# First version of the fused gated cross-attention and mixture-of-experts block, software-pipelined over eight chunks with hand-written semaphores

A Trainium2 kernel in raw Bass, reviewed for correctness before it was run.

## The reference

~~~python
import numpy as np
import jax
import jax.numpy as jnp
def _softmax(x, axis=-1):
    return jax.nn.softmax(x, axis=axis)
def _gelu(x):
    return jax.nn.gelu(x, approximate=True)
def _silu(x):
    return jax.nn.silu(x)
def _sigmoid(x):
    return jax.nn.sigmoid(x)
def _layernorm(x, axis=-1, eps=1e-05):
    m = jnp.mean(x, axis=axis, keepdims=True)
    v = jnp.var(x, axis=axis, keepdims=True)
    return (x - m) / jnp.sqrt(v + eps)
def _scatter_add(tgt, idx, src, axis=0):
    return tgt.at[idx].add(src)
def _segment_sum(src, seg, n):
    return jax.ops.segment_sum(src, seg, n)
kernel_name = 'mk_flamingo_gated_d1_seqx_r8_f64d92'
def setup_inputs(seed: int=0):
    np.random.seed(seed)
    _w = jnp.asarray
    def _rec_inputs():
        import jax
        import jax.numpy as jnp
        _rk = jax.random.key(seed)
        x = 7.22e-05 + 1 * jax.random.normal(jax.random.fold_in(_rk, 1), (32, 128, 128), jnp.float32)
        _lenS = 128 - jax.random.randint(jax.random.fold_in(_rk, 7), (32,), 0, max(1, 128 // 4) + 1, jnp.int32)
        _lenS2 = 128 - jax.random.randint(jax.random.fold_in(_rk, 8), (32,), 0, max(1, 128 // 4) + 1, jnp.int32)
        itok_S_0_31 = jax.random.randint(jax.random.fold_in(_rk, 11), (128,), 0, 32, jnp.int32)
        _ctx_1024P = jax.random.normal(jax.random.fold_in(_rk, 12), (32, 16, 128), jnp.float32)
        _ctx_1024c = jax.random.dirichlet(jax.random.fold_in(_rk, 512), 0.3 * jnp.ones((16,), jnp.float32), (32, 128))
        _ctx_1024t = jnp.einsum('bsk,bkd->bsd', _ctx_1024c, _ctx_1024P)
        _ctx_1024t = _ctx_1024t * jax.lax.rsqrt(jnp.mean(jnp.square(_ctx_1024t)) + 1e-12) * 0.953939
        ctx_1024 = 0.000121155 + 1.00018 * (_ctx_1024t + 0.3 * jax.random.normal(jax.random.fold_in(_rk, 612), (32, 128, 128), jnp.float32))
        _g = jax.random.normal(jax.random.fold_in(_rk, 9001), (2, 1), jnp.float32)
        _g = jnp.sign(_g) * jnp.maximum(jnp.abs(_g), 1.0) + (_g == 0) * 1.0
        g_xattn = _g[0]
        g_ffn = _g[1]
        return (x, itok_S_0_31, ctx_1024, g_xattn, g_ffn)
    x, itok_S_0_31, ctx_1024, g_xattn, g_ffn = _rec_inputs()
    def _L0_xattn_setup():
        import jax, jax.numpy as jnp
        import numpy as np
        NUM_LAYERS = 32
        IN_SIZE = 128
        OUT_SIZE = 128
        B, S = (32, 32)
        key = jax.random.key(seed)
        k1, k2, k3 = jax.random.split(key, 3)
        x = jax.random.normal(k1, (B, S, IN_SIZE), dtype=jnp.float32)
        layer_idx = jax.random.randint(k2, (S,), 0, NUM_LAYERS, dtype=jnp.int32)
        weight = jax.random.normal(k3, (NUM_LAYERS, OUT_SIZE, IN_SIZE), dtype=jnp.float32)
        return {'x': x, 'layer_idx': layer_idx, 'weight': weight}
    _L0_xattn_all = _L0_xattn_setup()
    _L0_xattn_in = {k: v for k, v in _L0_xattn_all.items() if k in ()}
    del _L0_xattn_all
    def _L0_ffn_setup():
        import jax, jax.numpy as jnp
        import numpy as np
        B, L, D = (2, 256, 128)
        E = 15
        H = D * 1
        K = 3
        T = 1.0
        key = jax.random.key(seed)
        ks = jax.random.split(key, 12)
        s = 0.02
        return {'x': jax.random.normal(ks[0], (B, L, D), dtype=jnp.float32), 'router_W': jax.random.normal(ks[1], (D, E), dtype=jnp.float32) * s, 'router_b': jnp.zeros((E,), dtype=jnp.float32), 'sW1': jax.random.normal(ks[2], (D, H), dtype=jnp.float32) * s, 'sb1': jnp.zeros((H,), dtype=jnp.float32), 'sW2': jax.random.normal(ks[3], (H, D), dtype=jnp.float32) * s, 'sb2': jnp.zeros((D,), dtype=jnp.float32), 'eW1': jax.random.normal(ks[4], (E, D, H), dtype=jnp.float32) * s, 'eb1': jnp.zeros((E, H), dtype=jnp.float32), 'eW2': jax.random.normal(ks[5], (E, H, D), dtype=jnp.float32) * s, 'eb2': jnp.zeros((E, D), dtype=jnp.float32)}
    _L0_ffn_all = _L0_ffn_setup()
    _L0_ffn_in = {k: v for k, v in _L0_ffn_all.items() if k in ('router_W', 'router_b', 'sW1', 'sb1', 'sW2', 'sb2', 'eW1', 'eb1', 'eW2', 'eb2')}
    del _L0_ffn_all
    return {'x': x, 'itok_S_0_31': itok_S_0_31, 'ctx_1024': ctx_1024, 'g_xattn': g_xattn, 'g_ffn': g_ffn, 'L0_ffn_router_W': _L0_ffn_in['router_W'], 'L0_ffn_router_b': _L0_ffn_in['router_b'], 'L0_ffn_sW1': _L0_ffn_in['sW1'], 'L0_ffn_sb1': _L0_ffn_in['sb1'], 'L0_ffn_sW2': _L0_ffn_in['sW2'], 'L0_ffn_sb2': _L0_ffn_in['sb2'], 'L0_ffn_eW1': _L0_ffn_in['eW1'], 'L0_ffn_eb1': _L0_ffn_in['eb1'], 'L0_ffn_eW2': _L0_ffn_in['eW2'], 'L0_ffn_eb2': _L0_ffn_in['eb2']}
def reference(x, itok_S_0_31, ctx_1024, g_xattn, g_ffn, L0_ffn_router_W, L0_ffn_router_b, L0_ffn_sW1, L0_ffn_sb1, L0_ffn_sW2, L0_ffn_sb2, L0_ffn_eW1, L0_ffn_eb1, L0_ffn_eW2, L0_ffn_eb2):
    import jax
    import jax.numpy as jnp
    def _L0_xattn_ref(x, layer_idx, weight):
        import jax, jax.numpy as jnp
        import numpy as np
        NUM_LAYERS = 32
        IN_SIZE = 128
        OUT_SIZE = 128
        B, S = (32, 32)
        w = weight[layer_idx]
        return jnp.einsum('bsd,sod->bso', x, w)
    def _L0_ffn_ref(x, router_W, router_b, sW1, sb1, sW2, sb2, eW1, eb1, eW2, eb2):
        import jax, jax.numpy as jnp
        import numpy as np
        B, L, D = (2, 256, 128)
        E = 15
        H = D * 1
        K = 3
        T = 1.0
        b, l, d = x.shape
        n = b * l
        xt = x.reshape(n, d)
        shared = jax.nn.relu(xt @ sW1 + sb1) @ sW2 + sb2
        logits = xt @ router_W + router_b
        probs = jax.nn.softmax(logits / T, axis=-1)
        top_p, top_i = jax.lax.top_k(probs, K)
        cw = jnp.zeros((n, E), dtype=probs.dtype)
        cw = cw.at[jnp.arange(n)[:, None], top_i].set(top_p)
        h = jax.nn.relu(jnp.einsum('nd,edh->neh', xt, eW1) + eb1)
        ye = jnp.einsum('neh,ehd->ned', h, eW2) + eb2
        routed = jnp.einsum('ned,ne->nd', ye, cw)
        return (shared + routed).reshape(b, l, d)
    x = x + jnp.tanh(g_xattn[0]) * _L0_xattn_ref(_layernorm(x, axis=-1), itok_S_0_31, ctx_1024)
    x = x + jnp.tanh(g_ffn[0]) * _L0_ffn_ref(_layernorm(x, axis=-1), L0_ffn_router_W, L0_ffn_router_b, L0_ffn_sW1, L0_ffn_sb1, L0_ffn_sW2, L0_ffn_sb2, L0_ffn_eW1, L0_ffn_eb1, L0_ffn_eW2, L0_ffn_eb2)
    return x
_drawn_inputs = setup_inputs
def setup_inputs(seed=0):
    import zlib
    import numpy as np
    out = dict(_drawn_inputs(seed))
    spreads = {'L0_ffn_router_b': (0.0, 0.8),
     'L0_ffn_sb1': (0.0, 0.8),
     'L0_ffn_sb2': (0.0, 0.661),
     'L0_ffn_eb1': (0.0, 0.8),
     'L0_ffn_eb2': (0.0, 0.8)}
    factors = {'L0_ffn_router_W': 8.0,
     'L0_ffn_sW1': 8.0,
     'L0_ffn_sW2': 8.0,
     'L0_ffn_eW1': 8.0,
     'L0_ffn_eW2': 8.0}
    for name, (base, spread) in spreads.items():
        noise = np.random.default_rng([zlib.crc32(name.encode()), seed]).standard_normal(out[name].shape)
        drawn = base * np.exp(spread * noise) if base else spread * noise
        out[name] = jnp.asarray(drawn.astype(out[name].dtype))
    for name, factor in factors.items():
        out[name] = (out[name] * factor).astype(out[name].dtype)
    return out
~~~

## The kernel

A first version; none has passed the check yet.

The kernel handles the 128 positions in eight chunks of 16 positions by 32 batch rows. It overlaps the sixteen expert products of one chunk with the norms, cross product, router and gates of the next and with the output of the previous one. Expert products run as three float32r matmuls on high and low parts. The first-layer bias is folded into a max against its negative plus one closing matmul with offset rows, and gates reach all partitions through a DRAM scratch. Each engine writes its schedule as two peeled ends around a `Fori` of three trips, with waits computed from the chunk pair `(k, r)`.

~~~python
import numpy as np
import concourse.bass as bass
from concourse import mybir
from contextlib import ExitStack
F32 = mybir.dt.float32
F32R = mybir.dt.float32r
I32 = mybir.dt.int32
ALU = mybir.AluOpType
ACT = mybir.ActivationFunctionType
AX = mybir.AxisListType
EPS = 1e-5
TOPK = 3
def count(chunk, per, plus=0):
    k, r = chunk
    return k * (2 * per) + (r * per + plus)
def count_slot(chunk, per):
    k, r = chunk
    return k * per + ((r // 2 + 1) * per)
def held(eng, name, value):
    if isinstance(value, int):
        return value
    reg = eng.alloc_register(name)
    eng.reg_mov(reg, value)
    return reg
def before(chunk, n=1):
    return (chunk[0], chunk[1] - n)
def after(chunk):
    return (chunk[0], chunk[1] + 1)
def gated_moe_block(nc, x, itok, ctx_w, g_xattn, g_ffn, router_W, router_b, sW1, sb1, sW2, sb2,
                    eW1, eb1, eW2, eb2, out):
    NB, S, D = x.shape
    NMAT = ctx_w.shape[0]
    E = router_W.shape[1]
    NE = E + 1
    Q = 4
    TI = 4
    CS = Q * TI
    C = CS * NB
    NCHUNK = S // CS
    P = 128
    H = sW1.shape[1]
    assert D == P and H == P and NB == 32 and NCHUNK % 2 == 0
    NZ = 4
    NT = 4
    LAG = 3
    CG = 4
    GROUP = [range(0, 3), range(3, 7), range(7, 11), range(11, 15)]
    PADK = TOPK + 5
    EW = E + 5
    POOL_LO = [u for u in range(NE) if u % 3 != 1]
    DVE_LO = [u for u in range(NE) if u % 3 == 1]
    def lo_count(chunk, u, mine):
        return count(chunk, len(mine), len([v for v in mine if v <= u]))
    ctx = ExitStack()
    with ctx:
        def sb(name, shape, dt=F32):
            return ctx.enter_context(nc.sbuf_tensor(name, shape, dt))
        def ps(name, shape):
            return ctx.enter_context(nc.psum_tensor(name, shape, F32))
        def sem(name):
            return ctx.enter_context(nc.semaphore(name))
        scratch = nc.dram_tensor("gates_scratch", (NCHUNK, E, C), F32, kind="Internal").ap()
        ident = sb("ident", [P, P])
        ctxT = sb("ctxT", [P, NMAT, P])
        W1h, W1l = sb("W1h", [P, NE, H], F32R), sb("W1l", [P, NE, H], F32R)
        W2h, W2l = sb("W2h", [P, NE, D], F32R), sb("W2l", [P, NE, D], F32R)
        W2n = sb("W2n", [P, NE, D])
        rWh, rWl = sb("rWh", [P, NE], F32R), sb("rWl", [P, NE], F32R)
        rW = sb("rW", [P, NE])
        rb = sb("rb", [P, E])
        idx_raw, idx_neg, idx = sb("idx_raw", [1, S], I32), sb("idx_neg", [1, S], I32), sb("idx", [1, S], I32)
        gates_in, tg = sb("gates_in", [P, 2]), sb("tg", [P, 2])
        b1rows, b2rows, offrows = sb("b1rows", [NE, H]), sb("b2rows", [NE, D]), sb("offrows", [NE, D])
        b1T, nb1T, offT = sb("b1T", [P, NE]), sb("nb1T", [P, NE]), sb("offT", [P, NE])
        xin = [sb(f"xin{p}", [P, TI, D]) for p in range(2)]
        x1 = [sb(f"x1_{p}", [P, TI, D]) for p in range(2)]
        xn = sb("xn", [P, TI, D])
        xn2 = sb("xn2", [P, TI, D])
        xnT = sb("xnT", [P, TI, P])
        Wg = [sb(f"Wg{p}", [P, CS, P]) for p in range(2)]
        x2h = [sb(f"x2h{p}", [P, C], F32R) for p in range(2)]
        x2l = [sb(f"x2l{p}", [P, C], F32R) for p in range(2)]
        stats = sb("stats", [P, TI, 6])
        mv = sb("mv", [P, TI, 2])
        veps, rstd, mhalf = sb("veps", [P, TI]), sb("rstd", [P, TI]), sb("mhalf", [P, TI])
        lg = sb("lg", [P, TI, E])
        ex = sb("ex", [P, TI, E])
        mx, sm, rs = sb("mx", [P, TI]), sb("sm", [P, TI]), sb("rs", [P, TI])
        pr = sb("pr", [P, TI, EW])
        rest = sb("rest", [P, TI, EW])
        top = sb("top", [P, TI, 8])
        cw = sb("cw", [P, TI, NE])
        cwT = [sb(f"cwT{p}", [NE, C]) for p in range(2)]
        cwB = [sb(f"cwB{p}", [P, E, C]) for p in range(2)]
        t = [sb(f"t{n}", [P, C]) for n in range(NT)]
        th = [sb(f"th{n}", [P, C], F32R) for n in range(NT)]
        tl = [sb(f"tl{n}", [P, C], F32R) for n in range(NT)]
        ysb = sb("ysb", [P, C])
        ob = [sb(f"ob{p}", [P, TI, D]) for p in range(2)]
        early = cwB[1][:, :, :].rearrange("p e c -> p (e c)")
        ctxn = early[:, 0:NMAT * P].rearrange("p (m d) -> p m d", m=NMAT)
        W1n = early[:, NMAT * P:NMAT * P + NE * H].rearrange("p (e h) -> p e h", e=NE)
        z = [ps(f"z{n}", [P, C]) for n in range(NZ)]
        y = ps("y", [P, C])
        tp = ps("tp", [P, C])
        att = ps("att", [P, C])
        misc = ps("misc", [P, C])
        s_idx, s_gate, s_bias, s_w1, s_w2, s_rw = (sem(n) for n in
            ("idx_loaded", "g_loaded", "bias_loaded", "W1_loaded", "W2_loaded", "router_loaded"))
        s_ctx = [sem(f"ctx_loaded{n}") for n in range(2)]
        s_x = [sem(f"x_loaded{p}") for p in range(2)]
        s_wg = [sem(f"gathered{p}") for p in range(2)]
        s_scr = sem("gates_written")
        s_cwb = [[sem(f"gates_spread{p}_{g}") for g in range(CG)] for p in range(2)]
        s_out = [sem(f"out_stored{p}") for p in range(2)]
        s_ident, s_idv, s_idxok, s_rwpad, s_tg = (sem(n) for n in
            ("ident_made", "idx_step", "idx_ready", "router_padded", "tanh_ready"))
        s_ctp, s_ctev = sem("ctx_transposed"), sem("ctx_copied")
        s_b1T, s_b1c, s_off, s_offc, s_offT, s_offr = (sem(n) for n in
            ("b1_transposed", "b1_copied", "off_summed", "off_copied", "off_transposed", "off_ready"))
        s_whi, s_wlo, s_wrest = sem("W_hi_made"), sem("W_lo_made"), sem("rW_split")
        s_fill, s_mh = sem("fillers_set"), sem("minus_half_set")
        s_bn, s_ag, s_ve, s_rs1, s_xn = (sem(n) for n in
            ("ln1_stats", "ln1_meanvar", "ln1_var_eps", "ln1_rstd", "ln1_done"))
        s_bn2, s_ag2, s_ve2, s_rs2, s_xn2 = (sem(n) for n in
            ("ln2_stats", "ln2_meanvar", "ln2_var_eps", "ln2_rstd", "ln2_done"))
        s_t1, s_e1, s_att, s_x1, s_t2, s_x2h, s_x2l = (sem(n) for n in
            ("xn_transposed", "xnT_copied", "att_done", "x1_ready", "xn2_transposed", "x2_hi", "x2_lo"))
        s_lg, s_lb, s_mx, s_sub, s_exp, s_sm, s_rc, s_pr, s_top, s_low, s_mr, s_cw = (sem(n) for n in
            ("logits", "logits_biased", "logit_max", "logits_shifted", "exps", "exp_sum", "exp_sum_inv",
             "probs", "top8", "top3", "top_removed", "gates"))
        s_t3, s_cwT = sem("gates_transposed"), sem("gatesT_copied")
        s_z, s_a, s_hi, s_loP, s_loD, s_h2 = (sem(n) for n in
            ("z_done", "t_ready", "t_hi", "t_lo_pool", "t_lo_vector", "y_added"))
        s_y, s_ys, s_t4, s_fin = (sem(n) for n in ("y_done", "y_copied", "y_transposed", "out_ready"))
        block = ctx.enter_context(nc.Block())
        INNER = NCHUNK // 2 - 1
        @block.sync
        def _(sp):
            def load_x(c):
                k, r = c
                if r >= 2:
                    sp.wait_ge(s_x1, count(before(c, 2), 1, 1))
                for q in range(Q):
                    rows = x[:, bass.ds(k * (2 * CS) + (r * CS + TI * q), TI), :]
                    sp.dma_start(xin[r % 2][32 * q:32 * q + 32, :, :].rearrange("p i d -> p (i d)"),
                                 rows.rearrange("b i d -> b (i d)")).then_inc(s_x[r % 2], 16)
            def gather(c):
                k, r = c
                at = [sp.value_load(idx[0:1, bass.ds(k * (2 * CS) + (r * CS + n), 1)],
                                    min_val=0, max_val=NMAT - 1) for n in range(CS)]
                if r >= 2:
                    sp.wait_ge(s_att, count(before(c, 2), 1, 1))
                if r == 0:
                    sp.wait_ge(s_ctev, NMAT // TI)
                for n in range(CS):
                    sp.dma_start(Wg[r % 2][:, n, :],
                                 ctxT[:, bass.ds(at[n], 1), :].rearrange("p a o -> p (a o)"))\
                      .then_inc(s_wg[r % 2], 16)
            def spread_gates(c):
                k, r = c
                used = held(sp, f"used{r}", count(before(c, 1), NE)) if r >= 2 else 0
                written = held(sp, f"written{r}", count(c, 16, 16))
                sp.wait_ge(s_cwT, count(c, 1, 1))
                sp.dma_start(scratch[bass.ds(k * 2 + r, 1), :, :].rearrange("a e c -> (a e) c"),
                             cwT[r % 2][0:E, :]).then_inc(s_scr, 16)
                if r >= 2:
                    sp.wait_ge(s_a, used)
                elif r == 1:
                    sp.wait_ge(s_wlo, 4)
                    sp.wait_ge(s_ctp, NMAT // TI)
                sp.wait_ge(s_scr, written)
                for g, es in enumerate(GROUP):
                    src = scratch[bass.ds(k * 2 + r, 1), es[0]:es[-1] + 1, :].rearrange("a e c -> (a e c)")
                    sp.dma_start(cwB[r % 2][:, es[0]:es[-1] + 1, :].rearrange("p e c -> p (e c)"),
                                 src.partition_broadcast(P)).then_inc(s_cwb[r % 2][g], 16)
            def store(c):
                k, r = c
                sp.wait_ge(s_fin, count(c, 1, 1))
                for q in range(Q):
                    rows = out[:, bass.ds(k * (2 * CS) + (r * CS + TI * q), TI), :]
                    sp.dma_start(rows.rearrange("b i d -> b (i d)"),
                                 ob[r % 2][32 * q:32 * q + 32, :, :].rearrange("p i d -> p (i d)"))\
                      .then_inc(s_out[r % 2], 16)
            sp.dma_start(idx_raw[:, :], itok.rearrange("(a n) -> a n", a=1)).then_inc(s_idx, 16)
            load_x((0, 0))
            half = NMAT // 2
            for n in range(2):
                sp.dma_start(ctxn[:, n * half:(n + 1) * half, :],
                             ctx_w[n * half:(n + 1) * half].rearrange("m o d -> o m d")).then_inc(s_ctx[n], 16)
            sp.dma_start(W1n[:, 0, :], sW1).then_inc(s_w1, 16)
            sp.dma_start(W1n[:, 1:NE, :], eW1.rearrange("e d h -> d e h")).then_inc(s_w1, 16)
            sp.dma_start(W2n[:, 0, :], sW2).then_inc(s_w2, 16)
            sp.dma_start(W2n[:, 1:NE, :], eW2.rearrange("e h d -> h e d")).then_inc(s_w2, 16)
            sp.wait_ge(s_idxok, 1)
            gather((0, 0))
            spread_gates((0, 0))
            load_x((0, 1))
            gather((0, 1))
            spread_gates((0, 1))
            with sp.Fori(0, INNER) as k:
                for r in (1, 2):
                    load_x((k, r + 1))
                    gather((k, r + 1))
                    store((k, r - 1))
                    spread_gates((k, r + 1))
            store((INNER, 0))
            store((INNER, 1))
            for p in range(2):
                sp.wait_ge(s_out[p], 16 * Q * (NCHUNK // 2))
        @block.gpsimd
        def _(pool):
            pool.memset(ident[:, :], 0.0).then_inc(s_ident, 1)
            pool.wait_ge(s_ident, 1)
            pool.affine_select(out=ident[:, :], in_=ident[:, :], compare_op=ALU.not_equal, fill=1.0,
                               base=0, pattern=[[-1, P]], channel_multiplier=1).then_inc(s_ident, 1)
            pool.memset(cw[:, :, E:NE], 1.0).then_inc(s_fill, 1)
            pool.memset(pr[:, :, E:EW], -1.0).then_inc(s_fill, 1)
            pool.memset(mhalf[:, :], -0.5).then_inc(s_mh, 1)
            pool.wait_ge(s_mh, 1)
            def rsqrt(c, ve, rsd):
                pool.wait_ge(ve, count(c, 1, 1))
                pool.tensor_tensor(rstd[:, :], veps[:, :], mhalf[:, :], ALU.pow).then_inc(rsd, 1)
            rsqrt((0, 0), s_ve, s_rs1)
            half = NE // 2
            for n, (raw, hi, lo) in enumerate(((W1n, W1h, W1l), (W2n, W2h, W2l))):
                for m in range(2):
                    pool.wait_ge(s_whi, 2 * n + m + 1)
                    sl = slice(m * half, (m + 1) * half)
                    pool.tensor_tensor(lo[:, sl, :], raw[:, sl, :], hi[:, sl, :].bitcast(F32),
                                       ALU.subtract).then_inc(s_wlo, 1)
            rsqrt((0, 0), s_ve2, s_rs2)
            def experts(c, front=True):
                for u in range(NE):
                    if front and u == 0:
                        rsqrt(after(c), s_ve, s_rs1)
                    if front and u == 4:
                        rsqrt(after(c), s_ve2, s_rs2)
                    if u not in POOL_LO:
                        continue
                    n = u % NT
                    pool.wait_ge(s_hi, count(c, NE, u + 1))
                    if c[1] > 0 or u >= NT:
                        pool.wait_ge(s_h2, count(c, NE, u + 1 - NT))
                    pool.tensor_tensor(tl[n][:, :], t[n][:, :], th[n][:, :].bitcast(F32),
                                       ALU.subtract).then_inc(s_loP, 1)
            experts((0, 0))
            with pool.Fori(0, INNER) as k:
                for r in (1, 2):
                    experts((k, r))
            experts((INNER, 1), False)
        @block.tensor
        def _(pe):
            def product(ps_out, wh, wl, xh, xl, start, stop, inc=None):
                nc.tensor.matmul(ps_out, wh, xh, start=start, stop=False)
                nc.tensor.matmul(ps_out, wh, xl, start=False, stop=False)
                return nc.tensor.matmul(ps_out, wl, xh, start=False, stop=stop)
            def transpose_xn(c):
                if c[1] > 0:
                    pe.wait_ge(s_cwT, count(c, 1))
                pe.wait_ge(s_xn, count(c, 1, 1))
                for i in range(TI):
                    mm = nc.tensor.transpose(tp[:, i * P:(i + 1) * P], xn[:, i, :], ident[:, :])
                mm.then_inc(s_t1, 1)
            def cross(c):
                pe.wait_ge(s_e1, count(c, 1, 1))
                pe.wait_ge(s_wg[c[1] % 2], count_slot(c, 16 * CS))
                if c[1] > 0:
                    pe.wait_ge(s_x1, count(c, 1))
                for i in range(TI):
                    for q in range(Q):
                        mm = nc.tensor.matmul(att[32 * q:32 * q + 32, i * D:(i + 1) * D],
                                              xnT[:, i, 32 * q:32 * q + 32], Wg[c[1] % 2][:, TI * q + i, :],
                                              start=True, stop=True)
                mm.then_inc(s_att, 1)
            def transpose_xn2(c):
                pe.wait_ge(s_xn2, count(c, 1, 1))
                for i in range(TI):
                    mm = nc.tensor.transpose(tp[:, i * P:(i + 1) * P], xn2[:, i, :], ident[:, :])
                mm.then_inc(s_t2, 1)
            def router(c):
                p = c[1] % 2
                pe.wait_ge(s_x2h, count(c, 1, 1))
                pe.wait_ge(s_x2l, count(c, 1, 1))
                if c[1] == 0:
                    pe.wait_ge(s_wrest, 2)
                if c[1] > 1:
                    pe.wait_ge(s_fin, count(before(c), 1))
                for i in range(TI):
                    sl = slice(i * P, (i + 1) * P)
                    mm = product(misc[:, i * NE:(i + 1) * NE], x2h[p][:, sl], x2l[p][:, sl],
                                 rWh[:, :], rWl[:, :], True, True)
                mm.then_inc(s_lg, 1)
            def transpose_gates(c):
                pe.wait_ge(s_cw, count(c, 1, 1))
                for i in range(TI):
                    mm = nc.tensor.transpose(tp[0:NE, i * P:(i + 1) * P], cw[:, i, :], ident[:, :])
                mm.then_inc(s_t3, 1)
            def first(c, u):
                p = c[1] % 2
                if u == 0:
                    pe.wait_ge(s_x2l, count(c, 1, 1))
                if c[1] > 0 or u >= NZ:
                    pe.wait_ge(s_a, count(c, NE, u + 1 - NZ))
                product(z[u % NZ][:, :], W1h[:, u, :], W1l[:, u, :], x2h[p][:, :], x2l[p][:, :],
                        True, True).then_inc(s_z, 1)
            def second(c, u):
                n = u % NT
                if u == 0 and c[1] > 0:
                    pe.wait_ge(s_ys, count(c, 1))
                pe.wait_ge(s_hi, count(c, NE, u + 1))
                if u in POOL_LO:
                    pe.wait_ge(s_loP, lo_count(c, u, POOL_LO))
                else:
                    pe.wait_ge(s_loD, lo_count(c, u, DVE_LO))
                product(y[:, :], W2h[:, u, :], W2l[:, u, :], th[n][:, :], tl[n][:, :],
                        u == 0, False).then_inc(s_h2, 1)
            def finish_y(c):
                nc.tensor.matmul(y[:, :], offrows[:, :], cwT[c[1] % 2][:, :], start=False, stop=True)\
                  .then_inc(s_y, 1)
            def transpose_y(c, logits_of):
                pe.wait_ge(s_ys, count(c, 1, 1))
                pe.wait_ge(s_lb, count(logits_of, 1, 1))
                for i in range(TI):
                    mm = nc.tensor.transpose(misc[:, i * P:(i + 1) * P], ysb[:, i * P:(i + 1) * P], ident[:, :])
                mm.then_inc(s_t4, 1)
            pe.wait_ge(s_ident, 2)
            transpose_xn((0, 0))
            for m in range(NMAT // TI):
                if m * TI % (NMAT // 2) == 0:
                    pe.wait_ge(s_ctx[m * TI // (NMAT // 2)], 16)
                if m >= NZ:
                    pe.wait_ge(s_ctev, m + 1 - NZ)
                for i in range(TI):
                    mm = nc.tensor.transpose(z[m % NZ][:, i * P:(i + 1) * P], ctxn[:, m * TI + i, :], ident[:, :])
                mm.then_inc(s_ctp, 1)
            pe.wait_ge(s_bias, 64)
            nc.tensor.transpose(misc[:, 0:NE], b1rows[:, :], ident[0:NE, 0:NE]).then_inc(s_b1T, 1)
            cross((0, 0))
            pe.wait_ge(s_b1c, 2)
            pe.wait_ge(s_w2, 32)
            for e in range(NE):
                mm = nc.tensor.matmul(misc[:, e:e + 1], W2n[:, (e + 1) % NE, :], b1T[:, e:e + 1], start=True, stop=True)
            mm.then_inc(s_off, 1)
            transpose_xn2((0, 0))
            pe.wait_ge(s_offc, 1)
            nc.tensor.transpose(misc[0:NE, P:2 * P], offT[:, :], ident[:, :]).then_inc(s_offT, 1)
            pe.wait_ge(s_offr, 1)
            router((0, 0))
            pe.wait_ge(s_ctev, NMAT // TI)
            pe.wait_ge(s_wlo, 4)
            def experts(c, front, prev=True):
                for u in range(NE):
                    first(c, u)
                    if u == 0 and not prev:
                        transpose_gates(c)
                    if u >= LAG:
                        second(c, u - LAG)
                    elif prev:
                        second(before(c), NE + u - LAG)
                    if u == LAG - 1 and prev:
                        finish_y(before(c))
                    if front:
                        if u == 1:
                            transpose_xn(after(c))
                        if u == 3:
                            cross(after(c))
                        if u == 7:
                            transpose_xn2(after(c))
                        if u == 8:
                            router(after(c))
                        if u == 11:
                            transpose_gates(after(c))
                    if u == 5 and prev:
                        transpose_y(before(c), c)
            experts((0, 0), True, prev=False)
            with pe.Fori(0, INNER) as k:
                for r in (1, 2):
                    experts((k, r), True)
            experts((INNER, 1), False)
            for u in range(NE - LAG, NE):
                second((INNER, 1), u)
            finish_y((INNER, 1))
            transpose_y((INNER, 1), (INNER, 1))
        @block.scalar
        def _(act):
            act.dma_start(gates_in[:, 0:1], g_xattn.partition_broadcast(P)).then_inc(s_gate, 16)
            act.dma_start(gates_in[:, 1:2], g_ffn.partition_broadcast(P)).then_inc(s_gate, 16)
            act.dma_start(b1rows[0:E, :], eb1).then_inc(s_bias, 16)
            act.dma_start(b1rows[E:NE, :], sb1.rearrange("(a n) -> a n", a=1)).then_inc(s_bias, 16)
            act.dma_start(b2rows[0:E, :], eb2).then_inc(s_bias, 16)
            act.dma_start(b2rows[E:NE, :], sb2.rearrange("(a n) -> a n", a=1)).then_inc(s_bias, 16)
            act.dma_start(rW[:, 0:E], router_W).then_inc(s_rw, 16)
            act.dma_start(rb[:, :], router_b.partition_broadcast(P)).then_inc(s_rw, 16)
            def copy_xnT(c):
                act.wait_ge(s_t1, count(c, 1, 1))
                if c[1] > 0:
                    act.wait_ge(s_att, count(c, 1))
                nc.scalar.activation(xnT[:, :, :].rearrange("p i t -> p (i t)"), tp[:, :], ACT.Copy).then_inc(s_e1, 1)
            def hi_x2(c):
                act.wait_ge(s_t2, count(c, 1, 1))
                if c[1] > 1:
                    act.wait_ge(s_z, count(before(c), NE))
                nc.scalar.activation(x2h[c[1] % 2][:, :], tp[:, :], ACT.Copy).then_inc(s_x2h, 1)
            def exps(c):
                act.wait_ge(s_sub, count(c, 1, 1))
                nc.scalar.activation(ex[:, :, :].rearrange("p i e -> p (i e)"),
                                     lg[:, :, :].rearrange("p i e -> p (i e)"), ACT.Exp).then_inc(s_exp, 1)
            def copy_gates(c):
                act.wait_ge(s_t3, count(c, 1, 1))
                if c[1] > 1:
                    act.wait_ge(s_y, count(before(c), 1))
                    act.wait_ge(s_scr, count(before(c), 16))
                nc.scalar.activation(cwT[c[1] % 2][:, :], tp[0:NE, :], ACT.Copy).then_inc(s_cwT, 1)
            def copy_y(c):
                act.wait_ge(s_y, count(c, 1, 1))
                if c[1] > 0:
                    act.wait_ge(s_t4, count(c, 1))
                nc.scalar.activation(ysb[:, :], y[:, :], ACT.Copy).then_inc(s_ys, 1)
            def experts(c, front, prev=True):
                for u in range(NE):
                    n = u % NT
                    act.wait_ge(s_a, count(c, NE, u + 1))
                    if c[1] > 0 or u >= NT:
                        act.wait_ge(s_h2, count(c, NE, u + 1 - NT))
                    nc.scalar.activation(th[n][:, :], t[n][:, :], ACT.Copy).then_inc(s_hi, 1)
                    if u == 0 and not prev:
                        copy_gates(c)
                    if front:
                        if u == 1:
                            copy_xnT(after(c))
                        if u == 6:
                            hi_x2(after(c))
                        if u == 8:
                            exps(after(c))
                        if u == 10:
                            copy_gates(after(c))
                    if u == LAG - 1 and prev:
                        copy_y(before(c))
            act.wait_ge(s_gate, 32)
            nc.scalar.activation(tg[:, :], gates_in[:, :], ACT.Tanh).then_inc(s_tg, 1)
            copy_xnT((0, 0))
            for m in range(0, NMAT // TI):
                act.wait_ge(s_ctp, m + 1)
                nc.scalar.activation(ctxT[:, m * TI:(m + 1) * TI, :].rearrange("p m o -> p (m o)"), z[m % NZ][:, :],
                                     ACT.Copy).then_inc(s_ctev, 1)
            half = NE // 2
            for n, (raw, hi, s) in enumerate(((W1n, W1h, s_w1), (W2n, W2h, s_w2))):
                act.wait_ge(s, 32)
                for m in range(2):
                    sl = slice(m * half, (m + 1) * half)
                    nc.scalar.activation(hi[:, sl, :].rearrange("p e h -> p (e h)"),
                                         raw[:, sl, :].rearrange("p e h -> p (e h)"), ACT.Copy).then_inc(s_whi, 1)
            hi_x2((0, 0))
            exps((0, 0))
            experts((0, 0), True, prev=False)
            with act.Fori(0, INNER) as k:
                for r in (1, 2):
                    experts((k, r), True)
            experts((INNER, 1), False)
            copy_y((INNER, 1))
        @block.vector
        def _(dve):
            def norm(c, src, dst, bn, ag, ve, rsd, done):
                turn = held(dve, f"{bn.name}{c[1]}", count(c, 1, 1))
                for i in range(TI):
                    last = nc.vector.bn_stats(stats[:, i, :], src[:, i, :])
                last.then_inc(bn, 1)
                dve.wait_ge(s_fill, 2)
                dve.wait_ge(bn, turn)
                for i in range(TI):
                    last = nc.vector.bn_aggr(mv[:, i, :], stats[:, i, :])
                last.then_inc(ag, 1)
                dve.wait_ge(ag, count(c, 1, 1))
                nc.vector.tensor_scalar_add(veps[:, :], mv[:, :, 1], EPS).then_inc(ve, 1)
                dve.wait_ge(rsd, count(c, 1, 1))
                for i in range(TI):
                    last = nc.vector.tensor_scalar(dst[:, i, :], src[:, i, :], mv[:, i, 0:1], rstd[:, i:i + 1],
                                                   ALU.subtract, ALU.mult)
                last.then_inc(done, 1)
            def norm1(c):
                dve.wait_ge(s_x[c[1] % 2], count_slot(c, 16 * Q))
                if c[1] > 0:
                    dve.wait_ge(s_t1, count(c, 1))
                norm(c, xin[c[1] % 2], xn, s_bn, s_ag, s_ve, s_rs1, s_xn)
            def add_cross(c):
                p = c[1] % 2
                dve.wait_ge(s_att, count(c, 1, 1))
                nc.vector.scalar_tensor_tensor(x1[p][:, :, :].rearrange("p i d -> p (i d)"), att[:, :], tg[:, 0:1],
                                               xin[p][:, :, :].rearrange("p i d -> p (i d)"),
                                               ALU.mult, ALU.add).then_inc(s_x1, 1)
            def norm2(c):
                dve.wait_ge(s_x1, count(c, 1, 1))
                if c[1] > 0:
                    dve.wait_ge(s_t2, count(c, 1))
                norm(c, x1[c[1] % 2], xn2, s_bn2, s_ag2, s_ve2, s_rs2, s_xn2)
            def lo_x2(c):
                p = c[1] % 2
                dve.wait_ge(s_x2h, count(c, 1, 1))
                nc.vector.tensor_tensor(x2l[p][:, :], tp[:, :], x2h[p][:, :].bitcast(F32),
                                        ALU.subtract).then_inc(s_x2l, 1)
            def over_experts(a):
                return a[:, :].unsqueeze(2).to_broadcast([P, TI, E])
            def shift_logits(c):
                dve.wait_ge(s_lg, count(c, 1, 1))
                if c[1] > 0:
                    dve.wait_ge(s_exp, count(c, 1))
                nc.vector.tensor_tensor(lg[:, :, :], misc[:, 0:TI * NE].rearrange("p (i e) -> p i e", i=TI)[:, :, 0:E],
                                        rb[:, :].unsqueeze(1).to_broadcast([P, TI, E]), ALU.add).then_inc(s_lb, 1)
                dve.wait_ge(s_lb, count(c, 1, 1))
                nc.vector.reduce_max(mx[:, :], lg[:, :, :], AX.X).then_inc(s_mx, 1)
                dve.wait_ge(s_mx, count(c, 1, 1))
                nc.vector.tensor_tensor(lg[:, :, :], lg[:, :, :], over_experts(mx), ALU.subtract).then_inc(s_sub, 1)
            def choose(c):
                dve.wait_ge(s_exp, count(c, 1, 1))
                nc.vector.reduce_sum(sm[:, :], ex[:, :, :], AX.X).then_inc(s_sm, 1)
                dve.wait_ge(s_sm, count(c, 1, 1))
                nc.vector.reciprocal(rs[:, :], sm[:, :]).then_inc(s_rc, 1)
                dve.wait_ge(s_rc, count(c, 1, 1))
                nc.vector.tensor_tensor(pr[:, :, 0:E], ex[:, :, :], over_experts(rs), ALU.mult).then_inc(s_pr, 1)
                dve.wait_ge(s_fill, 2)
                dve.wait_ge(s_pr, count(c, 1, 1))
                for i in range(TI):
                    last = nc.vector.max(top[:, i, :], pr[:, i, 0:E])
                last.then_inc(s_top, 1)
                dve.wait_ge(s_top, count(c, 1, 1))
                nc.vector.memset(top[:, :, TOPK:8], -1.0).then_inc(s_low, 1)
                dve.wait_ge(s_fill, 2)
                dve.wait_ge(s_low, count(c, 1, 1))
                for i in range(TI):
                    last = nc.vector.match_replace(rest[:, i, :], top[:, i, :], pr[:, i, :], 0.0)
                last.then_inc(s_mr, 1)
                dve.wait_ge(s_mr, count(c, 1, 1))
                if c[1] > 0:
                    dve.wait_ge(s_t3, count(c, 1))
                nc.vector.tensor_tensor(cw[:, :, 0:E], pr[:, :, 0:E], rest[:, :, 0:E], ALU.subtract).then_inc(s_cw, 1)
            def add_y(c):
                k, r = c
                p = r % 2
                dve.wait_ge(s_t4, count(c, 1, 1))
                if r >= 2:
                    dve.wait_ge(s_out[p], count_slot(before(c, 2), 16 * Q))
                nc.vector.scalar_tensor_tensor(ob[p][:, :, :].rearrange("p i d -> p (i d)"), misc[:, :], tg[:, 1:2],
                                               x1[p][:, :, :].rearrange("p i d -> p (i d)"),
                                               ALU.mult, ALU.add).then_inc(s_fin, 1)
            def scale(c, u):
                n = u % NT
                k, r = c
                dve.wait_ge(s_z, count(c, NE, u + 1))
                if r > 0 or u >= NT:
                    v = (u - NT) % NE
                    of = c if u >= NT else before(c)
                    dve.wait_ge(s_hi, count(c, NE, u + 1 - NT))
                    if v in POOL_LO:
                        dve.wait_ge(s_loP, lo_count(of, v, POOL_LO))
                    else:
                        dve.wait_ge(s_loD, lo_count(of, v, DVE_LO))
                if u == 0:
                    nc.vector.tensor_scalar(t[n][:, :], z[u % NZ][:, :], nb1T[:, 0:1], None, ALU.max).then_inc(s_a, 1)
                    return
                for g, es in enumerate(GROUP):
                    if es[0] == u - 1:
                        dve.wait_ge(s_cwb[r % 2][g], count_slot(c, 16))
                nc.vector.scalar_tensor_tensor(t[n][:, :], z[u % NZ][:, :], nb1T[:, u:u + 1],
                                               cwB[r % 2][:, u - 1, :], ALU.max, ALU.mult).then_inc(s_a, 1)
            def low(c, u):
                n = u % NT
                dve.wait_ge(s_hi, count(c, NE, u + 1))
                if c[1] > 0 or u >= NT:
                    dve.wait_ge(s_h2, count(c, NE, u + 1 - NT))
                nc.vector.tensor_tensor(tl[n][:, :], t[n][:, :], th[n][:, :].bitcast(F32),
                                        ALU.subtract).then_inc(s_loD, 1)
            def experts(c, front, prev=True):
                for u in range(NE):
                    scale(c, u)
                    if u - 1 in DVE_LO:
                        low(c, u - 1)
                    if front:
                        if u == 0:
                            norm1(after(c))
                        if u == 4:
                            add_cross(after(c))
                            norm2(after(c))
                        if u == 6:
                            lo_x2(after(c))
                        if u == 8:
                            shift_logits(after(c))
                        if u == 9:
                            choose(after(c))
                    if u == 6 and prev:
                        add_y(before(c))
                if NE - 1 in DVE_LO:
                    low(c, NE - 1)
            dve.wait_ge(s_idx, 16)
            nc.vector.tensor_scalar(idx_neg[:, :], idx_raw[:, :], 0.0, float(NMAT), ALU.is_lt, ALU.mult).then_inc(s_idv, 1)
            dve.wait_ge(s_idv, 1)
            nc.vector.tensor_tensor(idx_raw[:, :], idx_raw[:, :], idx_neg[:, :], ALU.add).then_inc(s_idv, 1)
            dve.wait_ge(s_idv, 2)
            nc.vector.tensor_scalar(idx[:, :], idx_raw[:, :], 0.0, float(NMAT - 1), ALU.max, ALU.min).then_inc(s_idxok, 1)
            norm1((0, 0))
            nc.vector.memset(rW[:, E:NE], 0.0).then_inc(s_rwpad, 1)
            dve.wait_ge(s_rwpad, 1)
            dve.wait_ge(s_rw, 32)
            nc.vector.tensor_copy(rWh[:, :], rW[:, :]).then_inc(s_wrest, 1)
            dve.wait_ge(s_wrest, 1)
            nc.vector.tensor_tensor(rWl[:, :], rW[:, :], rWh[:, :].bitcast(F32), ALU.subtract).then_inc(s_wrest, 1)
            dve.wait_ge(s_b1T, 1)
            nc.vector.tensor_copy(b1T[:, :], misc[:, 0:NE]).then_inc(s_b1c, 1)
            nc.vector.tensor_scalar(nb1T[:, 0:1], misc[:, E:NE], -1.0, None, ALU.mult)
            nc.vector.tensor_scalar(nb1T[:, 1:NE], misc[:, 0:E], -1.0, None, ALU.mult).then_inc(s_b1c, 1)
            dve.wait_ge(s_tg, 1)
            add_cross((0, 0))
            norm2((0, 0))
            dve.wait_ge(s_off, 1)
            nc.vector.tensor_copy(offT[:, :], misc[:, 0:NE]).then_inc(s_offc, 1)
            dve.wait_ge(s_offT, 1)
            nc.vector.tensor_tensor(offrows[:, :], misc[0:NE, P:2 * P], b2rows[:, :], ALU.add).then_inc(s_offr, 1)
            lo_x2((0, 0))
            dve.wait_ge(s_fill, 2)
            shift_logits((0, 0))
            choose((0, 0))
            experts((0, 0), True, prev=False)
            with dve.Fori(0, INNER) as k:
                for r in (1, 2):
                    experts((k, r), True)
            experts((INNER, 1), False)
            add_y((INNER, 1))
_INS = ['x', 'itok_S_0_31', 'ctx_1024', 'g_xattn', 'g_ffn', 'L0_ffn_router_W', 'L0_ffn_router_b', 'L0_ffn_sW1',
        'L0_ffn_sb1', 'L0_ffn_sW2', 'L0_ffn_sb2', 'L0_ffn_eW1', 'L0_ffn_eb1', 'L0_ffn_eW2', 'L0_ffn_eb2']
def kernel(**inputs):
    import numpy as _np
    import concourse.bacc as _bacc
    from concourse import mybir as _mybir
    from concourse.bass_utils import run_bass_kernel_spmd as _run
    nc = _bacc.Bacc("TRN2", target_bir_lowering=False, num_devices=1)
    arrays, args = {}, []
    for name in _INS:
        a = _np.ascontiguousarray(inputs[name])
        arrays[f"in_{name}"] = a
        args.append(nc.dram_tensor(f"in_{name}", a.shape, _mybir.dt.from_np(a.dtype), kind="ExternalInput").ap())
    x = arrays["in_x"]
    out = nc.dram_tensor("out_dram", x.shape, _mybir.dt.from_np(x.dtype), kind="ExternalOutput").ap()
    gated_moe_block(nc, *args, out)
    r = _run(nc, [arrays], core_ids=[0])
    return r.results[0]["out_dram"]
~~~

## The check

The check is the build for the chip, then a run in the instruction-level simulator with its race detector on. The run must end, and the outputs must be finite and agree with the reference within bounds. The ways it can end:

A. it passes
B. a data race: two accesses to the same memory (SBUF, PSUM or DRAM) that nothing orders, a PSUM bank conflict among them
C. a semaphore race: a wait that different increments can meet, or an increment or clear that is not ordered with a wait and can change what the wait sees
D. deadlock or hang: instructions wait on each other for ever, whether the build finds the cycle, the simulator stops, or the run times out
E. NaN or inf turns up in an output or on the way
F. wrong values: finite, but they differ from the reference by more than the check allows
G. a read of memory that was never written or still holds another tile's data, or an access out of bounds
H. the build refuses the kernel: no space, an operand or instruction that the hardware rules do not allow, or a check of the builder such as low-precision accumulation
I. the chip stops the program with an error

## The review, before the run

Constants: NCHUNK=8, CS=16, C=512, NE=16, INNER=3. A chunk `(k, r)` has index 2k+r. The loop bodies run experts on r=1 and r=2, so `after` gives r=2,3 and `before` gives r=0,1.

**Space.** SBUF sums to about 198,300 bytes per partition, under the roughly 208 KiB usable. PSUM is eight full banks: four `z`, then `y`, `tp`, `att`, `misc`. `early` needs 6144 of the 7680 elements in `cwB[1]`. Its reuse is held by `sp.wait_ge(s_wlo, 4)` and `sp.wait_ge(s_ctp, NMAT // TI)`.

**Expert ring.** These reuses check out:
- `z` on `s_a` at 16c+u-3.
- `t` on `s_hi` plus the matching low-part count.
- `th` and `tl` on `s_h2` at 16c+u-3.
- `y` on `s_ys`.

**Shared banks.** `tp` passes through xn, xn2 and gates, guarded by `s_e1`, `s_x2l` and `s_cwT`. `misc` is guarded by `s_lb` before `transpose_y` and `s_fin` before `router`. The final `transpose_y` follows `add_y(6)` through `s_a` and `s_hi`.

**DMA counts.** `s_x` is 64 per slot use, `s_wg` 256, `s_cwb` 16, `s_scr` 16 per chunk. Each slot is reloaded only after its consumer has waited for the full total, so no wait is met by a later transfer. `cwT` reuse waits on both `s_y` and `s_scr`.

**Deadlock.** One trip was walked across all engines. `hi_x2` at ACT u=6 needs PE u=7, which needs only DVE work through u=5. `copy_gates` at ACT u=10 needs PE u=11, which needs `s_a` at 16c+8. SP's `gather` and `spread_gates` run early enough. The prologue also resolves.

**Guards that test r.** Each helper must be read with the r it really receives. `copy_y` gets (k,0), so `if c[1] > 0` skips the `s_t4` wait on even chunks. That is harmless, because `s_y` follows the previous `transpose_y` in PE order. `load_x`, `gather` and `spread_gates` get r=2,3 in the loop, so their `r >= 2` guards fire.

**`ob`, the place of least trust.** DVE writes `ob[p]` in `add_y`, and SP's `store` reads it by DMA. The intended protection is `if r >= 2: dve.wait_ge(s_out[p], ...)`.

`add_y` is only called as `add_y(before(c))` with c=(k,1) or (k,2), and finally as `add_y((INNER, 1))`. So r is 0 or 1 on every call and the wait is never emitted. Chunk 2 is (1,0); it overwrites `ob[0]` with nothing ordering it after chunk 0's four store DMAs. The same holds for every chunk from 2 to 7.

The only other wait on `s_out` is SP's final one for 256. Later SP transfers that DVE does wait for, such as `s_cwb`, do not help. The Trainium skill's page "DMA: Bandwidth & Descriptors" says a later DMA's completion says nothing about an earlier one from the same issuer. The store probably finishes long before in time, but no semaphore proves it.

**`x1` slots.** There is a second fault, in values. Inside experts(c), DVE runs `add_cross(after(c))` at u=4, writing `x1[(c+1)%2]`. At u=6 it runs `add_y(before(c))`, reading `x1[(c-1)%2]`, which is the same buffer. The residual of chunks 0 to 5 is therefore taken from two chunks later. Both accesses are on DVE, and `norm2` waits on `s_x1` between them, so this is no race. It would show as finite, grossly wrong outputs if the run reached the comparison.

**Math and fills.** max(z,-b1)+b1 equals relu(z+b1). The `(e + 1) % NE` mapping is right. Five -1 fillers match the five -1 entries of `top`. `pr`, `cw` and `rW` fillers are written and waited for. `b2rows` is ordered for DVE through PE's `s_bias` wait. No NaN source was found.

The unordered `ob` accesses should be reported before values are compared.

Chances: A 1%, B 70%, C 2%, D 3%, E 1%, F 16%, G 1%, H 5%, I 1%.

Forecast: B

## The result

The version gave wrong values.

~~~text
output 0 (32, 128, 128): relative error 1.175e+00 (under 2e-2 is asked for); farthest at (19, 80, 39): 24.96417808532715 for -41.72231674194336
~~~

## The repair

A later version passed the same check. Against the failing version:

~~~diff
--- before.py
+++ after.py
@@ -184,6 +184,7 @@
                       .then_inc(s_out[r % 2], 16)
             sp.dma_start(idx_raw[:, :], itok.rearrange("(a n) -> a n", a=1)).then_inc(s_idx, 16)
             load_x((0, 0))
+            load_x((0, 1))
             half = NMAT // 2
             for n in range(2):
                 sp.dma_start(ctxn[:, n * half:(n + 1) * half, :],
@@ -194,16 +195,23 @@
             sp.dma_start(W2n[:, 1:NE, :], eW2.rearrange("e h d -> h e d")).then_inc(s_w2, 16)
             sp.wait_ge(s_idxok, 1)
             gather((0, 0))
+            gather((0, 1))
             spread_gates((0, 0))
-            load_x((0, 1))
-            gather((0, 1))
+            load_x((0, 2))
+            gather((0, 2))
             spread_gates((0, 1))
-            with sp.Fori(0, INNER) as k:
+            with sp.Fori(0, INNER - 1) as k:
                 for r in (1, 2):
-                    load_x((k, r + 1))
-                    gather((k, r + 1))
                     store((k, r - 1))
+                    load_x((k, r + 2))
+                    gather((k, r + 2))
                     spread_gates((k, r + 1))
+            store((INNER - 1, 0))
+            load_x((INNER - 1, 3))
+            gather((INNER - 1, 3))
+            spread_gates((INNER - 1, 2))
+            store((INNER - 1, 1))
+            spread_gates((INNER - 1, 3))
             store((INNER, 0))
             store((INNER, 1))
             for p in range(2):
@@ -363,7 +371,7 @@
                     if front:
                         if u == 1:
                             transpose_xn(after(c))
-                        if u == 3:
+                        if u == 4:
                             cross(after(c))
                         if u == 7:
                             transpose_xn2(after(c))
@@ -371,7 +379,7 @@
                             router(after(c))
                         if u == 11:
                             transpose_gates(after(c))
-                    if u == 5 and prev:
+                    if u == LAG + 1 and prev:
                         transpose_y(before(c), c)
             experts((0, 0), True, prev=False)
             with pe.Fori(0, INNER) as k:
@@ -461,8 +469,7 @@
             copy_y((INNER, 1))
         @block.vector
         def _(dve):
-            def norm(c, src, dst, bn, ag, ve, rsd, done):
-                turn = held(dve, f"{bn.name}{c[1]}", count(c, 1, 1))
+            def norm(c, turn, src, dst, bn, ag, ve, rsd, done):
                 for i in range(TI):
                     last = nc.vector.bn_stats(stats[:, i, :], src[:, i, :])
                 last.then_inc(bn, 1)
@@ -479,21 +486,25 @@
                                                    ALU.subtract, ALU.mult)
                 last.then_inc(done, 1)
             def norm1(c):
+                turn = held(dve, f"norm1_{c[1]}", count(c, 1, 1))
                 dve.wait_ge(s_x[c[1] % 2], count_slot(c, 16 * Q))
                 if c[1] > 0:
                     dve.wait_ge(s_t1, count(c, 1))
-                norm(c, xin[c[1] % 2], xn, s_bn, s_ag, s_ve, s_rs1, s_xn)
+                norm(c, turn, xin[c[1] % 2], xn, s_bn, s_ag, s_ve, s_rs1, s_xn)
             def add_cross(c):
                 p = c[1] % 2
+                if c[1] > 1:
+                    dve.wait_ge(s_fin, count(before(c), 1))
                 dve.wait_ge(s_att, count(c, 1, 1))
                 nc.vector.scalar_tensor_tensor(x1[p][:, :, :].rearrange("p i d -> p (i d)"), att[:, :], tg[:, 0:1],
                                                xin[p][:, :, :].rearrange("p i d -> p (i d)"),
                                                ALU.mult, ALU.add).then_inc(s_x1, 1)
             def norm2(c):
+                turn = held(dve, f"norm2_{c[1]}", count(c, 1, 1))
                 dve.wait_ge(s_x1, count(c, 1, 1))
                 if c[1] > 0:
                     dve.wait_ge(s_t2, count(c, 1))
-                norm(c, x1[c[1] % 2], xn2, s_bn2, s_ag2, s_ve2, s_rs2, s_xn2)
+                norm(c, turn, x1[c[1] % 2], xn2, s_bn2, s_ag2, s_ve2, s_rs2, s_xn2)
             def lo_x2(c):
                 p = c[1] % 2
                 dve.wait_ge(s_x2h, count(c, 1, 1))
@@ -575,10 +586,12 @@
                     scale(c, u)
                     if u - 1 in DVE_LO:
                         low(c, u - 1)
+                    if u == LAG + 2 and prev:
+                        add_y(before(c))
                     if front:
                         if u == 0:
                             norm1(after(c))
-                        if u == 4:
+                        if u == LAG + 2:
                             add_cross(after(c))
                             norm2(after(c))
                         if u == 6:
@@ -587,8 +600,6 @@
                             shift_logits(after(c))
                         if u == 9:
                             choose(after(c))
-                    if u == 6 and prev:
-                        add_y(before(c))
                 if NE - 1 in DVE_LO:
                     low(c, NE - 1)
             dve.wait_ge(s_idx, 16)
~~~

## Which parts matter

Each of these was run through the same check:

- only the part of the repair at lines 187 to 207 (from `half = NMAT // 2`) of the failing version: gave wrong values, as before
- only the part of the repair at lines 366 to 374 (from `if u == 3:`) of the failing version: gave wrong values, as before
- only the part of the repair at lines 581 to 591 (from `if u == 4:`) of the failing version: deadlocked ("DeadlockException: Deadlock detected! / simulate(): machine quiescent with 36 timeline(s) still parked — deadlock: /   core 0 I-1601: parked on SemWait { wait: SyncWait { sync_type: semaphore, id: 174, ant_name: Some("t_hi"), wait_mode: sem_ge_reg, wait_value: None, wait_reg: Some("Pool_tmp_1598") }, receive_overhead_ns: 8 }")
- the repair without its part at lines 187 to 207 (from `half = NMAT // 2`) of the failing version: passed the check
- the repair without its part at lines 366 to 374 (from `if u == 3:`) of the failing version: passed the check
- the repair without its part at lines 581 to 591 (from `if u == 4:`) of the failing version: deadlocked ("DeadlockException: Deadlock detected! / simulate(): machine quiescent with 26 timeline(s) still parked — deadlock: /   core 0 I-2128: parked on SemWait { wait: SyncWait { sync_type: semaphore, id: 148, ant_name: Some("ln2_var_eps"), wait_mode: sem_ge_reg, wait_value: None, wait_reg: Some("Pool_tmp_2100") }, receive_overhead_ns: 35 }")

## Why

**The fault.** `x1` has two slots, picked by `p = c[1] % 2`. Inside `experts(c, ...)` the Vector engine uses the slot for two different chunks:

- At `u == 4` it calls `add_cross(after(c))`, which writes `x1` for chunk c+1.
- At `if u == 6 and prev:` it calls `add_y(before(c))`, which reads `x1` for chunk c-1 as the residual.

Chunks c-1 and c+1 have the same parity, so they share a slot. The write comes first in code order. `norm2` also waits on `s_x1` in between, so the write is complete when the read runs. The accesses are ordered and finite, but the residual belongs to the chunk two places later.

`add_y` runs this way in the bodies for c = 1 to 6, so output chunks 0 to 5 are wrong, 96 of the 128 positions. The last body has `front=False`, so nothing overwrites the slots of chunks 6 and 7 before they are read. The reported position 80 is in chunk 80 // 16 = 5. There `ob` holds the `x1` of position 112 plus the expert term of position 80. Single values cannot be recomputed from what is printed. A relative error near 1 does fit an unrelated residual in three quarters of the output.

**What removes it.** `add_y(before(c))` moves up to `u == LAG + 2`, which is 5, placed ahead of the `front` calls. `add_cross` and `norm2` move to the same step. The old residual is then read before its slot is rewritten. This cures the fault. The new `s_fin` wait in `add_cross` also demands that `add_y(before(c))` has finished. Whether the check needs that wait on top of the new order was not run.

**The runs of parts.** Counted from the hunk header, lines 581 to 591 run from `if u == 4:` to the old `add_y` call. The new `add_y` call is inserted above line 578, so that part appears to delete the call without adding one. Both deadlocks fit this.

- *That part alone.* `s_fin` never rises. In `experts((0, 1))`, PE reaches `router((0, 2))` at u=8 and waits for `s_fin` ≥ 1. The Vector engine stops in `shift_logits` for want of those logits, and ACT stops in `exps`. Pool then reaches u=9 and waits for a `t_hi` count that ACT cannot reach. The printed park on `t_hi`, with a `Pool_tmp` register, matches.
- *The repair without that part.* In `experts((0, 1))` at u=4, `add_cross((0, 2))` waits for `s_fin` ≥ 1. Every `add_y((0, 0))` call that could raise it comes later in the same Vector stream. Pool, at `if front and u == 4:`, waits on `ln2_var_eps`, as printed. This also confirms the order in the failing version.

**What has nothing to do with it.** The repair passed without the sync-queue reordering at lines 187 to 207, and it passed without the PE changes at lines 366 to 374. Each of those alone still gave wrong values. The `turn` register move in `norm` was not run by itself; it changes no count.

**Not settled.** A smaller repair is probably the `add_y` move with `add_cross` after it, perhaps with the `s_fin` wait. Exactly that set was not run.

## On a chip

Yes, a chip would give the same wrong residual. The overwrite and the read are both on the Vector engine in program order, with a wait on `s_x1` between them, so no timing would restore the old value. This rests on the code; no chip run is shown.

## The review in hindsight

The review named the cause in full: `add_cross(after(c))` at u=4, `add_y(before(c))` at u=6, one shared slot, chunks 0 to 5. It gave F only 16% and chose B.

The step that went wrong was "The unordered `ob` accesses should be reported before values are compared." It rested on the claim that a later DMA's completion says nothing about an earlier one from the same issuer. The page "DMA: Bandwidth & Descriptors" is narrower. Its example is a later transfer on fewer engines. It also says that when a later descriptor completes on an engine's queue, an earlier one has finished reading.

The `ob` hazard is a read by `store`. After each `store` in the loop, SP issues a `spread_gates` on the same queue. Each store transfer spans 32 rows and each `cwB` broadcast that raises `s_cwb` spans 128, so by the page's rule both use 16 engines. The Vector engine waits on that `s_cwb` before it reuses the slot. The review dismissed exactly this chain.

The repair leaves the dead `if r >= 2` guard in `add_y`, and the check passed. What the detector counts as order is not shown.

## What to carry to other kernels

In a pipeline that works on chunks c-1, c and c+1 in one body, a two-slot buffer holds c-1 and c+1 in the same slot. Find the last read of the old chunk and the first write of the new one in code order. When both are on one engine with a completion wait between them, the wrong order is not a race but a wrong value, and a completion wait placed on the writer without moving the reader ahead of it turns it into a deadlock. A missing wait on a DMA that only reads a buffer may not be reported as a race: before forecasting one, check for a later transfer on the same queue, on every engine the earlier one used, that the writer does wait for. When writing a kernel, still wait on the reading DMA's own completion semaphore.
